# A change to a kernel

A Trainium2 kernel in raw Bass. Each change is traced through the code before it is run; then its result is given, and at the end why.

## The inputs

From the reference program:

~~~python
kernel_name = 'mk_gnn_resnorm_d4_gnn_r32_4f6c92'
~~~

The reference program's inputs, by name, type and shape:

~~~text
x: float32 [50000, 128]
src: int32 [25000]
dst: int32 [25000]
edge_attr_64: float32 [25000, 64]
L0_gnn_W1: float32 [128, 64]
L0_gnn_al1: float32 [4, 16]
L0_gnn_ar1: float32 [4, 16]
L0_gnn_b1: float32 [64]
L0_gnn_W2: float32 [64, 128]
L0_gnn_al2: float32 [1, 128]
L0_gnn_ar2: float32 [1, 128]
L0_gnn_b2: float32 [128]
L1_gnn_W: float32 [128, 128]
L1_gnn_b: float32 [128]
L2_gnn_W1: float32 [192, 128]
L2_gnn_b1: float32 [128]
L2_gnn_W2: float32 [128, 128]
L2_gnn_b2: float32 [128]
L2_gnn_Wm: float32 [128, 128]
L2_gnn_bm: float32 [128]
L2_gnn_Wx: float32 [128, 128]
L2_gnn_bx: float32 [128]
L2_gnn_Ws: float32 [128, 128]
L2_gnn_bs: float32 [128]
L3_gnn_W: float32 [128, 128]
L3_gnn_att: float32 [1, 256]
L3_gnn_bias: float32 [128]
~~~

## The kernel

This version passes the check below. Parts that the changes do not touch are left out, as marked.

~~~python
from contextlib import ExitStack
import concourse.bass as bass
from concourse import mybir
F32 = mybir.dt.float32
BF16 = mybir.dt.bfloat16
F16 = mybir.dt.float16
I32 = mybir.dt.int32
U32 = mybir.dt.uint32
U8 = mybir.dt.uint8
ALU = mybir.AluOpType
ACT = mybir.ActivationFunctionType
X = mybir.AxisListType.X
P = 128
N, E, F = 50000, 25000, 128
HEADS, HID = 4, 16
HF = HEADS * HID
FW = HF + HEADS
XW = FW + 3
PW = XW + HEADS
HW = HF + 2
EF = 64
GT = 4
GE = GT * P
NG = -(-E // GE)
NT = NG * GT
CH = 2 * P
HI = -(-N // P)
NQ = NT * P // CH
EP = NT * P
GA = (NG + 1) // 2
GB = NG - GA
TA, EA = GA * GT, GA * GE
QA = EA // CH
RING = 4
BODIES = NG // RING
NJ = N // P
NTAIL = N - NJ * P
NQD = 2 * NG
NC = NQD * GT
CN = 5
# ... lines 41 to 43 left out
NR = (NT * FW + 2 * GE) // GE
# ... lines 45 to 49 left out
assert NG % RING == 1 and NQ * 2 == NT and NJ == (NQD - 1) * GT + 2
def program(nc, x, src, dst, ea, W1, al1, ar1, b1, W2, al2, ar2, b2, L1W, L1b,
            M1, m1, M2, m2, Mm, bm, Mx, bx, Ms, bs, W3, att, b4, out):
    def dram(name, shape, dt=F32):
        return nc.dram_tensor(name, shape, dt, kind="Internal").ap()
# ... lines 55 to 70 stand in the diff
        def sb(name, shape, dt=F32):
            return ctx.enter_context(nc.sbuf_tensor(name, shape, dt))
        def sem(name):
            return ctx.enter_context(nc.semaphore(name))
        bank = [ctx.enter_context(nc.psum_tensor(f"bank{n}", [P, 512], F32)) for n in range(8)]
        ident = sb("ident", [P, P])
# ... lines 77 to 79 left out
        W2_s = sb("W2_s", [HF + 1, F])
        W2x = sb("W2x", [HF, HF + 2])
# ... lines 82 to 101 left out
        hrow = sb("hrow", [P, HW])
        iota = sb("iota", [P, HI], F16)
        pcol = sb("pcol", [P, 1])
        hpad = sb("hpad", [P, 1])
        dlo = sb("dlo", [P, NT])
        dhi = sb("dhi", [P, NT])
        shi = sb("shi", [P, NT])
# ... lines 109 to 114 stand in the diff
        cv = sb("cv", [P, 10, CH])
        first = sb("first", [P, CH])
        last = sb("last", [P, CH])
        contb = sb("contb", [P, 2, CH], U8)
        keepf = sb("keepf", [P, CH])
# ... lines 120 to 122 left out
        head = sb("head", [P, CH])
# ... lines 124 to 126 left out
        linkf = sb("linkf", [P, NQ])
        linkb = sb("linkb", [P, NQ])
        linkfp = sb("linkfp", [P, NQ])
        linkbp = sb("linkbp", [P, NQ])
        endd = sb("endd", [P, 2])
        cont = sb("cont", [P, EP], U8)
        idx = sb("idx", [P, 4, NT + 8], I32)
        SRC, DST, FIRST, HID = range(4)
        X1I, X3I = DST, HID
        lastR = sb("lastR", [P, NT])
        invR = sb("invR", [P, NT])
        big = sb("big", [P, NT * FW + 2 * GE])
        feat = big[:, 0:NT * FW].rearrange("p (t f) -> p t f", f=FW)
        def part(start, n):
            return big[:, start * GE:start * GE + n]
# ... lines 142 to 151 left out
        xload = sb("xload", [P, 2, GT, F])
        xloadf = xload[:, :, :, :].rearrange("p r t f -> p r (t f)")
        ring = sb("ring", [P, RING, 2, GT, F])
# ... lines 155 to 164 left out
        before, after, raw, tmpw = zz[:, 0:NQ], zz[:, NQ:2 * NQ], zz[:, 2 * P:3 * P], zz[:, 3 * P:4 * P]
# ... lines 166 to 182 left out
        est = sb("est", [P, NT, 2])
        ecov = sb("ecov", [P, NT, CN])
        alpha3, found = dlo[:, :], dhi
# ... lines 186 to 191 left out
        logit, own = feat[:, :, HF:HF + 1], feat[:, :, HF + 1]
        alpha = sb("alpha", [P, NT, HEADS])
        logit4, own4 = alpha[:, :, 1:2], alpha[:, :, 2]
        carry = sb("carry", [P, 4, HEADS])
        R1 = G
        bnd = hidt[:, 0:1].bitcast(I32)
        bndf = hidt[:, 1:2]
        spare = ring[:, 3, 1, :, :].rearrange("p t f -> p (t f)")
        W2d, crow, cB = spare[:, 0:2 * HW], spare[0:HEADS, 2 * HW:2 * HW + P], spare[:, 400:401]
# ... lines 201 to 206 stand in the diff
        ohlo = [xloadf.rearrange("p r e -> p (r e)").bitcast(BF16)[:, n * GE:(n + 1) * GE].rearrange("p (c n) -> p c n", n=P)
                for n in range(4)]
# ... lines 209 to 217 left out
        cvf = cv[:, :, :].rearrange("p n c -> p (n c)")
        etemps = [cvf[:, n * NT:(n + 1) * NT] for n in range(4)]
        ntemps = [cvf[:, 4 * NT + n * NC:4 * NT + (n + 1) * NC] for n in range(4)]
# ... lines 221 to 225 left out
        rload = ring[:, :, 1]
# ... lines 227 to 235 left out
        def S(name):
            return sem_of(shared(name)[0])
        SHARED = {
# ... lines 239 to 245 stand in the diff
            "mm": (1, {"a": 1, "b": 1, "d": 1, "e": 1, "h": 1}),
            "z": (1, {"c": 1, "d": 1, "e": 1, "f": 1, "h": 1}),
# ... lines 248 to 281 left out
        def need(eng, name, n, per=1):
            if n > 0:
                wait(eng, name, n * per)
# ... lines 285 to 304 left out
        def slot_done(eng, name, i, j, per, lag=0):
            n = i + 1 - lag
            if isinstance(n, int) and n <= 0:
                return
            wait(eng, f"{name}{j}", n * per)
        class Chain:
# ... lines 311 to 313 left out
            def do(self, ins):
                ins.then_inc(S("dve_chain"), 1)
                Chain.done += 1
                return ins
            def hold(self):
                self.eng.wait_ge(S("dve_chain"), Chain.done)
            def link(self, ins):
                self.do(ins)
                self.hold()
        def four(g):
            return bass.ds(g * GT, GT)
# ... lines 325 to 358 left out
        def prep_loads(eng, half):
            eng.wait_ge(S("pads"), 1)
            for to, frm in (edges[:4], edges[4:])[half]:
                eng.dma_start(to, frm).then_inc(S("edges"), 16)
            if half:
                for n, frm in ((SRC, src), (DST, dst)):
                    eng.dma_start(idx[:, n, GT:GT + RING * GT], frm[0:RING * GE].rearrange("(c p) -> p c", p=P),
                                  allow_slow_non_contiguous=True).then_inc(S("idx0"), 16)
            for to, frm in loads[half::2]:
                eng.dma_start(to, frm).then_inc(S("weights"), 16)
        def prep_sync(sp):
            prep_loads(sp, 0)
            sp.wait_ge(S("srclo"), 1)
            sp.dma_start(srclo_d.rearrange("(q c) -> q c", c=CH), srclo[0:NQ, :]).then_inc(S("srclo_out"), 16)
            sp.wait_ge(S("cont_made"), 2)
            sp.dma_start(cont_d[0, :].rearrange("(q c) -> q c", c=CH), contb[0:NQ, 0, :]).then_inc(S("cont_out"), 16)
            sp.dma_start(cont_d[1, :].rearrange("(q c) -> q c", c=CH), contb[0:NQ, 1, :]) \
                .then_inc(S("cont_out"), 16)
            sp.wait_ge(S("cont_out"), 32)
            for n in range(2):
                k = (EA, EP - EA)[n]
                sp.dma_start(cont[n * HF:(n + 1) * HF, 0:k], cont_d[0, n * EA:n * EA + k].partition_broadcast(HF)) \
                    .then_inc(S("cont_in"), 16)
            sp.wait_ge(S("srclo_out"), 16)
            sp.wait_ge(S("hrow"), 1)
# ... lines 384 to 389 stand in the diff
            nc.gpsimd.iota(iota_i[:], [[1, HI]], base=0, channel_multiplier=0).then_inc(S("iotas"), 1)
# ... lines 391 to 396 stand in the diff
            nc.gpsimd.memset(after, 1.0).then_inc(made, 1)
            pool.wait_ge(made, 4)
            nc.gpsimd.affine_select(out=tri, in_=tri, compare_op=ALU.is_ge, fill=0.0, base=0,
                                    pattern=[[1, P]], channel_multiplier=-1).then_inc(made, 1)
            nc.gpsimd.affine_select(out=ident[:], in_=ident[:], compare_op=ALU.not_equal, fill=1.0, base=0,
                                    pattern=[[-1, P]], channel_multiplier=1).then_inc(made, 1)
            nc.gpsimd.affine_select(out=before, in_=before, compare_op=ALU.is_gt, fill=0.0, base=0,
                                    pattern=[[1, NQ]], channel_multiplier=-1).then_inc(made, 1)
            nc.gpsimd.affine_select(out=after, in_=after, compare_op=ALU.is_gt, fill=0.0, base=0,
                                    pattern=[[-1, NQ]], channel_multiplier=1).then_inc(made, 1)
        def prep_tensor(pe):
            pe.wait_ge(S("shapes"), 8)
            pe.wait_ge(S("prep_dve"), PREP_DVE["ends"])
            nc.tensor.transpose(bank[5][0:NQ, 0:NQ], cv[0:NQ, 1, 0:1].to_broadcast([NQ, NQ]), ident[0:NQ, 0:NQ])
            nc.tensor.transpose(bank[5][0:NQ, P:P + NQ], cv[0:NQ, 1, CH - 1:CH].to_broadcast([NQ, NQ]),
                                ident[0:NQ, 0:NQ]).then_inc(S("prep_pe"), 1)
            pe.wait_ge(S("prep_dve"), PREP_DVE["links"])
            nc.tensor.matmul(bank[6][0:NQ, 0:1], linkf[0:NQ, :], cv[0:NQ, 6, CH - 1:CH], start=True, stop=True)
            nc.tensor.matmul(bank[6][0:NQ, 1:2], linkb[0:NQ, :], cv[0:NQ, 7, 0:1],
                             start=True, stop=True).then_inc(S("prep_pe"), 1)
            pe.wait_ge(S("prep_dve"), PREP_DVE["tomake"])
            for m in range(5):
                if m % 2 == 0 and m:
                    pe.wait_ge(S("torow"), m)
                for r in range(2):
                    ins = nc.tensor.transpose(bank[m % 2][:, r * P:r * P + NQ],
                                              rowsrc[m][0:NQ, r * P:(r + 1) * P], ident[0:NQ, 0:NQ])
                ins.then_inc(S("rowps"), 1)
            pe.wait_ge(S("torow"), 5)
            pe.wait_ge(S("weights"), 16 * LOADS)
            nc.tensor.transpose(bank[0][:, 0:P], raw, ident[:])
            nc.tensor.transpose(bank[0][:, P:2 * P], W3_s[:], ident[:]).then_inc(S("prep_pe"), 1)
            pe.wait_ge(S("prep_dve"), PREP_DVE["biasc"])
            for n in range(4):
                ins = nc.tensor.transpose(bank[1][:, n * P:(n + 1) * P], biasc[:, n, :], ident[:])
            ins.then_inc(S("prep_pe"), 1)
            nc.tensor.transpose(bank[7][:, 0:P], bias[:, 2, :], ident[:]).then_inc(S("prep_pe"), 1)
# ... lines 434 to 442 left out
            nc.tensor.matmul(bank[4][:, 0:HW], hcol, W2x[:, 0:HW], start=True, stop=True).then_inc(S("prep_pe"), 1)
        rowsrc = [cv[:, 0, :], cv[:, 2, :], cv[:, 4, :], last, cv[:, 5, :]]
        raw4 = [msg[:, 0, n, :] for n in range(4)]
        def prep_vector(v):
            c = Chain(v)
            for t in (e_src, e_dst, e_prev, e_next):
                c.do(v.memset(t[:], 0 if t is e_src else N))
            c.hold()
# ... lines 451 to 457 stand in the diff
            c.do(v.tensor_copy(rc1[:], rc_i[:]))
            for t in (cross, ecov):
# ... lines 460 to 463 left out
            for n, t in ((0, e_src), (1, e_dst), (8, e_prev), (9, e_next)):
                c.do(v.tensor_copy(cv[:, n, :], t[:]))
            c.do(v.tensor_scalar(lo_i[:], e_src[:], P - 1, None, ALU.bitwise_and))
            c.hold()
            v.tensor_copy(srclo, lo_i[:]).then_inc(S("srclo"), 1)
            q = slice(0, NQ)
            v.sem_inc(S("prep_dve"), 1)
            c.do(v.tensor_tensor(first[:], cv[:, 1, :], cv[:, 8, :], ALU.not_equal))
            c.do(v.tensor_tensor(last[:], cv[:, 1, :], cv[:, 9, :], ALU.not_equal))
            v.tensor_tensor(contb[:, 0, :], cv[:, 1, :], cv[:, 8, :], ALU.is_equal).then_inc(S("cont_made"), 1)
            v.tensor_tensor(contb[:, 1, :], cv[:, 1, ::-1], cv[:, 9, ::-1], ALU.is_equal).then_inc(S("cont_made"), 1)
            c.hold()
            c.do(v.tensor_scalar(keepf[:], first[:], -1.0, 1.0, ALU.mult, ALU.add))
            c.do(v.tensor_scalar(keepb[:], last[:], -1.0, 1.0, ALU.mult, ALU.add))
            c.hold()
            c.do(v.memset(keepf[:, 0:1], 0.0))
            c.do(v.memset(keepb[:, CH - 1:CH], 0.0))
            c.do(v.tensor_scalar(head[:], cv[:, 1, :], cv[:, 1, 0:1], None, ALU.is_equal))
            c.do(v.tensor_scalar(tail[:], cv[:, 1, :], cv[:, 1, CH - 1:CH], None, ALU.is_equal))
            c.hold()
# ... lines 484 to 508 left out
            for m in range(5):
                v.wait_ge(S("rowps"), m + 1)
                to = idx[:, m, GT:GT + NT] if m < 3 else (lastR if m == 3 else invR)[:, :]
                q0 = RING * GT // 2 if m < 2 else 0
                to = to.rearrange("p (q r) -> p r q", r=2)[:, :, q0:]
                v.tensor_copy(to, bank[m % 2][:, 0:2 * P].rearrange("p (r q) -> p r q", r=2)[:, :, q0:NQ]) \
                    .then_inc(S("torow"), 1)
            v.wait_ge(S("torow"), 5)
# ... lines 517 to 539 left out
            c.hold()
# ... lines 541 to 547 left out
            c.hold()
# ... lines 549 to 557 left out
            c.do(v.tensor_scalar(b1c[:, 2:3], b1c[:, 0:1], 0.0, None, ALU.max))
            v.wait_ge(S("b1exp"), 1)
            c.hold()
# ... lines 561 to 567 stand in the diff
                c.do(v.tensor_scalar(cols_i[n], idx[:, kind, GT:GT + NT], by, None, op))
            c.hold()
            for to, frm in ((dlo, cols_i[0]), (dhi, cols_i[1]), (shi, cols_i[2])):
                c.do(v.tensor_copy(to[:], frm))
            c.do(v.tensor_scalar(hpad[:], pcol[:], float(EP + 1), None, ALU.add))
            c.hold()
# ... lines 574 to 580 left out
        def gather(pool, to, table, kind, g, done):
            for c in range(GT):
                nc.gpsimd.indirect_dma_start(
                    to(c), None, table, bass.IndirectOffsetOnAxis(ap=idx[:, kind, (g + 1) * GT + c:(g + 1) * GT + c + 1].bitcast(U32), axis=0)
                ).then_inc(done, 16)
        def scatter(pool, frm, table, kind, g, done):
            for c in range(GT):
                nc.gpsimd.indirect_dma_start(
                    table, bass.IndirectOffsetOnAxis(ap=idx[:, kind, (g + 1) * GT + c:(g + 1) * GT + c + 1].bitcast(U32), axis=0), frm(c), None,
                    bounds_check=N - 1, oob_is_err=False).then_inc(done, 16)
# ... lines 591 to 598 left out
        def norm_var(v, tag):
            def stage(i, j):
                count(v, tag + "_bn", i, j)
                pause(v)
                for k in range(GT):
                    ins = v.bn_aggr(mv[:, 0, k, :], stats[:, k, :])
                ins.then_inc(S(tag + "_var"), 1)
            return stage
# ... lines 607 to 634 left out
        Q = slice(0, NQ)
        def softmax_tensor(pe, turn, nh, lg, work, spread, own=None):
            ee, fs, bs_ = work[3], work[4], work[5]
            fm, bm_ = work[1], work[2]
            if spread is not None:
                kind = spread[0]
                link = linkf if kind is first else linkb
                at = slice(CH - 1, CH) if kind is first else slice(0, 1)
# ... lines 643 to 689 left out
        def softmax_vector(v, turn, nh, work, spread, guard, to):
# ... lines 691 to 749 left out
            c.hold()
            v.sem_inc(S("sm_sum"), 1)
            if spread is None:
# ... lines 753 to 758 left out
                c.hold()
                v.sem_inc(S("half_dve"), 1)
            c.link(v.tensor_tensor(flat(tot), flat(fs), flat(ee), ALU.subtract))
            c.link(v.tensor_tensor(flat(tot), flat(tot), flat(bs_), ALU.add))
            v.wait_ge(S("sm_sumcarry"), turn + 1)
            c.link(v.tensor_copy(carry[Q, 2, 0:nh], bank[6][Q, 0:nh]))
            c.link(v.tensor_copy(carry[Q, 3, 0:nh], bank[6][Q, nh:2 * nh]))
            for n, edge in ((2, head), (3, tail)):
                for h in range(nh):
                    c.do(v.scalar_tensor_tensor(tot[Q, h, :], edge[Q, :], carry[Q, n, h:h + 1], tot[Q, h, :],
                                                ALU.mult, ALU.add))
                c.hold()
            if guard:
                c.link(v.tensor_scalar(flat(tot), flat(tot), guard, None, ALU.add))
            c.link(v.reciprocal(flat(fs), flat(tot)))
            c.link(v.tensor_tensor(flat(ee), flat(ee), flat(fs), ALU.mult))
# ... lines 775 to 781 stand in the diff
                                              ident[0:nh, 0:nh].unsqueeze(2).to_broadcast([nh, nh, HF // nh]), ALU.mult,
                                              ALU.mult))
                v.sem_inc(S("half_dve"), 1)
            v.wait_ge(S("sm_back"), turn + 1)
            for r in range(2):
                c.do(v.tensor_copy(to.rearrange("p (q r) h -> p r h q", r=2)[:, r, :, :],
                                   bank[r][:, 0:nh * NQ].rearrange("p (h q) -> p h q", h=nh)))
            c.hold()
        def softmax_scalar(a, turn, nh, work):
            a.wait_ge(S("sm_centred"), turn + 1)
            nc.scalar.activation(work[3][Q].rearrange("p h c -> p (h c)"), work[0][Q].rearrange("p h c -> p (h c)"),
                                 ACT.Exp).then_inc(S("sm_exp"), 1)
        xmain = x[0:NJ * P, :].rearrange("(p j) f -> p j f", p=P)
        omain = out[0:NJ * P, :].rearrange("(p j) f -> p j f", p=P)
        def quad_load(sp, q, to, done):
            if q < NQD - 1:
                sp.dma_start(to, xmain[:, q * GT:(q + 1) * GT, :]).then_inc(done, 32)
            else:
                sp.dma_start(to[:, 0:2, :], xmain[:, NJ - 2:NJ, :]).then_inc(done, 16)
                sp.dma_start(to[0:NTAIL, 2, :], x[NJ * P:N, :]).then_inc(done, 16)
        def quad_store(sp, q, frm, done):
            if q < NQD - 1:
                sp.dma_start(omain[:, q * GT:(q + 1) * GT, :], frm).then_inc(done, 32)
            else:
                sp.dma_start(omain[:, NJ - 2:NJ, :], frm[:, 0:2, :]).then_inc(done, 16)
                sp.dma_start(out[NJ * P:N, :], frm[0:NTAIL, 2, :]).then_inc(done, 16)
        def quad_in(eng, q):
            eng.wait_ge(S(f"dq{q % DQ}"), 32 * (q // DQ + 1))
        def a_pool(pool):
            def step(i, j):
# ... lines 812 to 814 left out
                if g == RING:
                    pool.wait_ge(S("torow"), 2)
# ... lines 817 to 845 left out
        def a_tensor(pe):
            def hist_add(g):
                need(pe, "hist_oh", g + 1)
                for c in range(GT):
                    t = GT * g + c
                    k = min(P, E - t * P)
                    ins = nc.tensor.matmul(bank[1][:, 0:HI], ohlo[g % 4][0:k, c, :], ohhi[g % 4][0:k, c, :],
                                           start=t == 0, stop=t == NT - 1)
                ins.then_inc(S("hist_mm"), 1)
            def stat_turn(q):
                quad_in(pe, q)
                need(pe, "n_dxT", q)
# ... lines 858 to 868 stand in the diff
                                           start=True, stop=True)
                ins.then_inc(S("n_dmm"), 1)
            def turn(g):
                for n in range(2):
# ... lines 873 to 877 left out
                    for c in range(GT):
                        ins = nc.tensor.transpose(bank[2 + n][:, c * P:(c + 1) * P], ring[:, g % RING, n, c, :],
                                                  ident[:])
                    ins.then_inc(S("a_tr"), 1)
            def project(g):
# ... lines 883 to 885 left out
                for c in range(GT):
                    o = bank[6 + s][:, c * PW:(c + 1) * PW]
                    nc.tensor.matmul(o[:, 0:XW], xT[:, s, 0, c * P:(c + 1) * P], W1x[:], start=True, stop=True)
                    ins = nc.tensor.matmul(o[:, XW:PW], xT[:, s, 1, c * P:(c + 1) * P], W1r[:], start=True, stop=True)
                ins.then_inc(S("a_mm"), 1)
            for g in range(NG + 1):
                if g < NG:
                    hist_add(g)
                    stat_turn(2 * g)
                    turn(g)
                    products(2 * g)
# ... lines 897 to 901 left out
        def a_scalar(a):
            def stat_columns(q):
                need(a, "n_dtr", q + 1)
                need(a, "n_dmm", q - 1)
                nc.scalar.activation(dxT[:, q % 2, :], bank[0][:], ACT.Copy).then_inc(S("n_dxT"), 1)
            def columns(g):
                s, j = g % 2, g % RING
                need(a, "a_mm", g - 1)
                for n in range(2):
# ... lines 911 to 914 left out
                    nc.scalar.activation(xT[:, s, n, :], bank[2 + n][:], ACT.Copy).then_inc(S("a_xT"), 1)
            def feats(g):
                need(a, "a_mm", g + 1)
                o = bank[6 + g % 2][:, 0:GT * PW].rearrange("p (c f) -> p c f", f=PW)
                nc.scalar.activation(feat[:, four(g), :], o[:, :, 0:FW], ACT.Copy)
                nc.scalar.activation(ecov[:, four(g), 0:3], o[:, :, FW:XW], ACT.Copy)
                nc.scalar.activation(alpha[:, four(g), :], o[:, :, XW:PW], ACT.Copy).then_inc(S("a_feat"), 1)
# ... lines 922 to 930 left out
        def a_vector(v):
            def build(n):
                s = n % 4
                need(v, "hist_mm", n - 3)
                for c in range(GT):
                    t = GT * n + c
                    v.tensor_scalar(ohlo[s][:, c, :], iota[:, 0:P], dlo[:, t:t + 1], None, ALU.is_equal)
                    ins = v.tensor_scalar(ohhi[s][:, c, :], iota[:], dhi[:, t:t + 1], None, ALU.is_equal)
                ins.then_inc(S("hist_oh"), 1)
            def seen(g):
                gathered(v, "a", g, GT * 16)
                need(v, "a_agg", g)
                for k in range(GT):
                    v.bn_stats(stats[:, k, :], ring[:, g % RING, 0, k, :])
# ... lines 945 to 949 left out
            def moments(g):
# ... lines 951 to 953 left out
                for k in range(2 * GT):
                    ins = v.bn_aggr(stat[:, 2 * GT * g + k, :], stats[:, GT + k, :])
# ... lines 956 to 961 stand in the diff
            c = Chain(v)
            c.do(v.tensor_copy(bndf, bnd))
# ... lines 964 to 969 stand in the diff
                if g < NG:
                    seen(g)
                    if g + 2 < NG:
                        build(g + 2)
                    moments(g)
# ... lines 975 to 980 left out
            v.tensor_tensor(feat[:, :, HF:FW], feat[:, :, HF:FW], alpha[:], ALU.add)
# ... lines 982 to 1099 left out
        def rows_of_biases(v):
            ch = Chain(v)
            def step():
                for t in range(GT):
                    for k, n in ((0, 1), (1, 2), (2, 3), (3, None), (4, 0)):
                        row = ones[0:32, :] if n is None else biasc[0:32, n, :]
                        at = ident[0:32, CN * t + k:CN * t + k + 1]
# ... lines 1107 to 1113 left out
        RATES = (3, 7, 11, 15, 19)
        def b_vector(v):
# ... lines 1116 to 1138 left out
            extra = dict(zip(RATES, [edge[0], map_table(v), edge[1], rows_of_biases(v), edge[2]]))
# ... lines 1140 to 1196 left out
        def b_scalar(a):
# ... lines 1198 to 1207 left out
            def rows(j):
# ... lines 1209 to 1211 left out
                    for k in range(n):
                        wait(a, f"b_out{2 * s + k}", 16 * (j // 2))
# ... lines 1214 to 1223 stand in the diff
                if j < GA:
                    split(j)
                if j >= 2:
                    rows(j - 2)
                if j in extra:
# ... lines 1229 to 1257 stand in the diff
                need(pool, "c_hid", g + 1)
                need(pool, "c_copy", g + 1 - RING)
                gather(pool, lambda c: ring[:, j, 0, c, 0:HW], hidden_e, HID, g, S(f"c_in{j}"))
            at_tiles(step)
        sx = xTf[:, 0:2 * GE].rearrange("p (s e) -> p s e", s=2)
        def local_tensor(pe):
            def factors(g):
                need(pe, "s_ecT", g)
                nc.tensor.transpose(bank[6][0:GT * CN, 0:P], ecov[:, four(g), :].rearrange("p t k -> p (t k)"),
                                    ident[:]).then_inc(S("s_tr"), 1)
            def local(g):
# ... lines 1269 to 1272 left out
                nc.tensor.matmul(bank[5 + 2 * s][:], ident[:], rload[:, g % RING].rearrange("p t f -> p (t f)"), start=True, stop=False)
# ... lines 1274 to 1276 left out
        def local_scalar(a):
            def factors(g):
                need(a, "s_tr", g + 1)
                need(a, "s_mm", g - 3)
                nc.scalar.activation(hcT[g % 4], bank[6][0:GT * CN, 0:P], ACT.Copy).then_inc(S("s_ecT"), 1)
# ... lines 1282 to 1290 left out
        def local_store(sp, g):
            need(sp, "s_row", g + 1)
            sp.dma_start(edge_row(x3s_e, g), sx[:, g % 2, :]).then_inc(S(f"s_out{g % 2}"), 16)
# ... lines 1294 to 1320 left out
        def node_sum(v, q, to, b):
            need(v, "o_mm", q + 1)
            need(v, "o_x", q + 1)
            v.tensor_tensor(to, b[:].rearrange("p (t f) -> p t f", f=F), to, ALU.add).then_inc(S("o_row"), 1)
        def c_vector(v):
            ch = Chain(v)
            LEAD = 3
            def hot(n):
                v.wait_ge(S(f"slb{n % 4}"), 16 * (n // 4 + 1))
                need(v, "look_mm", GT * (n - 2))
                v.tensor_scalar(oht[n % 3], slb[n % 4], pcol[:], None, ALU.is_equal).then_inc(S("look_oh"), 1)
# ... lines 1332 to 1357 left out
            extra = {8: node[0], 17: node[1], 26: node[2], 35: node[3], 36: scaled}
# ... lines 1359 to 1363 left out
            for g in range(NG):
# ... lines 1365 to 1370 left out
                if g in extra:
                    extra[g]()
            one, x1i = cv[:, 4, 0:NT], cv[:, 5, 0:NT]
            ch.link(v.tensor_scalar(one, found[:], 0.0, None, ALU.is_equal))
            ch.link(v.tensor_tensor(x1i, one, rc1[:], ALU.mult))
            ch.link(v.scalar_tensor_tensor(idx[:, X1I, GT:GT + NT], x1i, -1.0, found[:], ALU.add, ALU.add))
# ... lines 1377 to 1388 stand in the diff
                slot_done(a, "c_out", g // RING, g % RING, 16, 1)
                norm_apply(z[:, g % 2], outr[:, g % RING], est[:, four(g), :]).then_inc(S("c_row"), 1)
# ... lines 1391 to 1397 stand in the diff
            factors, local = local_scalar(a)
            for g in range(NG + 3):
# ... lines 1400 to 1407 left out
                if g in extra:
                    extra[g]()
# ... lines 1410 to 1480 left out
        def attend_pool(pool, tag, table, kind, rev):
            def step(i, j):
                g = RING * i + j
                count(pool, tag + "_row", i, j)
                scatter(pool, lambda c: outr[:, j, c, :], table, kind, NG - 1 - g if rev else g, S(f"{tag}_sc{j}"))
            at_tiles(step)
            for j in range(RING):
                wait(pool, f"{tag}_sc{j}", GT * 16 * (BODIES + (j == 0)))
        def linear_sync(sp, tag, table, to, rev, used, more=None, also=()):
# ... lines 1490 to 1494 left out
            def rows(i, j):
# ... lines 1496 to 1502 left out
            def store(i, j):
                g = RING * i + j
                count(sp, tag + "_row", i, j)
                sp.dma_start(edge_row(to, NG - 1 - g if rev else g), outf[:, j, :]).then_inc(S(f"{tag}_out{j}"), 16)
# ... lines 1507 to 1518 left out
        def e_tensor(pe):
# ... lines 1520 to 1534 left out
            def edges(i, j):
# ... lines 1536 to 1539 left out
                for c in range(GT):
                    ins = nc.tensor.transpose(bank[6 + s][0:EF, c * P:(c + 1) * P], e_ea[:, j, c, :], ident[:])
                ins.then_inc(S("e_eatr"), 1)
            def back(i, j):
# ... lines 1544 to 1547 left out
                for c in range(GT):
                    ins = nc.tensor.transpose(bank[4 + s][:, c * P:(c + 1) * P], outr[:, j, c, :], ident[:])
# ... lines 1550 to 1552 left out
        e_eaT = [t[0:EF] for t in (dqf[:, 0, :], dqf[:, 1, :], dqf[:, 2, :], xTf[:, 2 * GE:3 * GE])]
        e_xT = [dqf[:, 3, :], dqf[:, 4, :], xTf[:, 0:GE], xTf[:, GE:2 * GE]]
        def e_turn_sync(sp):
# ... lines 1556 to 1561 stand in the diff
                full = n // P
                sp.dma_start(e_ea[:, j, 0:full, :], ea[base:base + full * P, :].rearrange("(c p) f -> p c f", p=P)) \
                    .then_inc(S(f"e_xs{j}"), 16 if n % P else 32)
                if n % P:
                    sp.dma_start(e_ea[0:n % P, j, full, :], ea[base + full * P:E, :]).then_inc(S(f"e_xs{j}"), 16)
# ... lines 1567 to 1569 left out
            def rows(i, j):
                need(sp, "e_xT", RING * i + j + 1)
                sp.dma_start(x2T_e[RING * i + j], e_xT[j]).then_inc(S(f"e_xo{j}"), 16)
            return (-2, load), (2, edges), (5, rows)
        def e_vector(v):
# ... lines 1575 to 1585 left out
            def add_bias(i, j):
                s = j % 2
# ... lines 1588 to 1596 stand in the diff
                norm_sqrt(a, "e", i, j)
                count(a, "e_st", i, j)
                need(a, "e_xtr", RING * i + j + 1 - RING)
                norm_apply(z[:, s], outr[:, j], rn[:, s]).then_inc(S("e_row"), 1)
            def edges(i, j):
# ... lines 1602 to 1606 left out
                nc.scalar.activation(e_eaT[j], bank[6 + s][0:EF, :], ACT.Copy).then_inc(S("e_eaT"), 1)
            def back(i, j):
# ... lines 1609 to 1613 left out
                nc.scalar.activation(e_xT[j], bank[4 + s][:], ACT.Copy).then_inc(S("e_xT"), 1)
            pipeline(a, [(1, edges), (2, step), (4, back)])
        f_x = ring[:, :, 0].rearrange("p s t f -> p s (t f)")
        f_ea = ring[0:EF, :, 1].rearrange("p s t f -> p s (t f)")
        def reverse_masks(sp, to):
            sp.dma_start(to.rearrange("p (q c) -> p q c", c=CH),
                         cont_d[1, :].rearrange("(q c) -> q c", c=CH)[::-1, :].partition_broadcast(P)) \
                .then_inc(S("cont_in"), 16)
        def f_sync(sp):
# ... lines 1623 to 1628 left out
            def store(i, j):
                g = NG - 1 - (RING * i + j)
                count(sp, "f_row", i, j)
                sp.dma_start(edge_row(x3_e, g), outf[:, j, :]).then_inc(S(f"f_out{j}"), 16)
# ... lines 1633 to 1665 left out
        def f_scalar(a):
# ... lines 1667 to 1676 left out
            def means(i, j):
# ... lines 1678 to 1681 left out
                for c in range(GT):
                    ins = nc.scalar.activation(zA[:, s, c, :], f_rows(s, c)[:, 0:F], ACT.Copy,
# ... lines 1684 to 1690 left out
            def root(i, j):
                norm_sqrt(a, "f", i, j)
# ... lines 1693 to 1699 stand in the diff
        def f_vector(v):
            def scale(i, j):
# ... lines 1702 to 1735 left out
            def residual(i, j):
# ... lines 1737 to 1740 left out
                for n in range(2):
                    rows = bank[4 + s + 2 * n][:].rearrange("p (t n f) -> p t n f", t=2, n=2)[:, :, 1, :]
# ... lines 1743 to 1746 left out
        def g_pool(pool):
            def step(i, j):
                g = RING * i + j
                to = g_rows(g)
# ... lines 1751 to 1757 left out
        def g_vector(v):
            c = Chain(v)
            def step(g):
# ... lines 1761 to 1770 left out
                v.tensor_copy(logit4[:, four(g), 0], dots[:, 0:GT, 1]).then_inc(S("g_dot"), 1)
# ... lines 1772 to 1783 left out
        def g_tensor(pe):
            def factors(q):
# ... lines 1786 to 1788 left out
                nc.tensor.transpose(bank[q % 2][0:GT * CN, 0:P], node_factors(q), ident[:]).then_inc(S("o_tr"), 1)
            def rows(q):
# ... lines 1791 to 1799 left out
        def g_scalar(a):
            for q in range(QC, NQD):
# ... lines 1802 to 1804 left out
                nc.scalar.activation(ecT[q % 4], bank[q % 2][0:GT * CN, 0:P], ACT.Copy).then_inc(S("o_cT"), 1)
# ... lines 1806 to 1843 left out
        def _(sp):
# ... lines 1845 to 1864 left out
            linear_sync(sp, "h", x3_e, None, True, "_z", xs_e)
            barrier(sp)
        @block.gpsimd
        def _(pool):
# ... lines 1869 to 1875 left out
            barrier(pool)
            barrier(pool)
# ... lines 1878 to 1884 stand in the diff
            attend_pool(pool, "h", out, FIRST, True)
            barrier(pool)
        @block.tensor
        def _(pe):
# ... lines 1889 to 1892 left out
            softmax_tensor(pe, 0, HEADS, feat[:, :, HF:FW], wide, None)
# ... lines 1894 to 1897 left out
            softmax_tensor(pe, 1, 1, logit[:, :, 0:1], slim, (last,), own)
            barrier(pe)
            attend_tensor(pe, "d", HF, W2_s, 0)
# ... lines 1901 to 1907 left out
            softmax_tensor(pe, 2, 1, logit4, slim, (first,), own4)
# ... lines 1909 to 1977 left out
~~~

## The check

Each version is built for the chip and then run in the instruction-level simulator with its race detector on. The run must end, and the outputs must be finite and agree with the reference within bounds. A version can fail by a data race, a semaphore race, a deadlock, NaN or inf, wrong values, a read of memory that it has not written, or a refusal by the build. The simulator fills memory that was never written with NaN and refuses most reads of bytes that still belong to an earlier tile.

## Change 1, to the kernel above

~~~diff
--- before.py
+++ after.py
@@ -55,16 +55,15 @@
     hidden_e = dram("hidden_e", (EP + P, HW))
     srclo_d = dram("srclo_d", (EP,), BF16)
     x1_t = dram("x1_t", (2 * EP, F))
-    x3_t = dram("x3_t", (N + EP, F))
+    x3_t = dram("x3_t", (2 * EP, F))
     xd_e = dram("xd_e", (NG, P, GT * F))
     xsrc_e = dram("xsrc_e", (NG, P, GT * F))
     x1_e = x1_t[0:EP, :].rearrange("(g p c) f -> g p (c f)", p=P, c=GT)
     x1s_e = x1_t[EP:2 * EP, :].rearrange("(g p c) f -> g p (c f)", p=P, c=GT)
-    x3s_e = x3_t[N:N + EP, :].rearrange("(g p c) f -> g p (c f)", p=P, c=GT)
-    x3_n = x3_t[0:N, :]
+    x3_e = x3_t[0:EP, :].rearrange("(g p c) f -> g p (c f)", p=P, c=GT)
+    x3s_e = x3_t[EP:2 * EP, :].rearrange("(g p c) f -> g p (c f)", p=P, c=GT)
     x2T_e = dram("x2T_e", (NG, P, GE))
     eaT_e = dram("eaT_e", (NG, EF, GE))
-    x3_e = dram("x3_e", (NG, P, GT * F))
     xs_e = dram("xs_e", (NG, P, GT * F))
     cont_d = dram("cont_d", (2, EP), U8)
     with ExitStack() as ctx:
@@ -109,6 +108,7 @@
         table = sb("table", [P, 2, HI], BF16)
         rc1 = sb("rc1", [P, NT])
         hidt = sb("hidt", [P, GT])
+        oddp = sb("oddp", [P, 1])
         DBt = sb("DB", [P, GT, F])
         DB, tri = DBt[0:32], DBt[:, 0, :]
         wmean = sb("wmean", [P, 4])
@@ -201,6 +201,9 @@
         mal = ring[:, 2, 1, :, :].rearrange("p t f -> p (t f)")[:, 0:TA * HEADS].rearrange("p (t h) -> p t h", h=HEADS)
         spans = cv[:, 9, 0:TA]
         own2 = big[:, 0:2 * TA * FW].rearrange("p (a t f) -> p a t f", a=2, f=FW)[:, :, :, HF + 1]
+        firstpos = cv[:, 4, 0:2 * TA]
+        firstpos2 = firstpos.rearrange("p (a t) -> p a t", a=2)
+        srcfirst = feat[:, :, HF + 2]
         brow = xlast[0:1, 0:GE]
         zf, Gf = (t.rearrange("p s e -> p (s e)") for t in (z[:, :, :, :].rearrange("p s t f -> p s (t f)"), G[:, :, :]))
         xTf = xT[:, :, :, :].rearrange("p s n e -> p (s n e)")
@@ -239,7 +242,7 @@
             "in": (4, {"a": GT * 16, "c": GT * 16, "e": GT * 16, "g": GT * 16}),
             "out": (4, {"a": 16, "b": 16, "c": 16, "d": 16, "e": 16, "f": 16, "g": 16}),
             "xs": (4, {"e": 32, "f": 32, "h": 16}),
-            "sc": (4, {"f": GT * 16, "h": GT * 16}),
+            "sc": (4, {"h": GT * 16}),
             "ld": (4, {"c": 16, "d": 16, "e": 16, "g": 16, "h": 16}),
             "tr": (1, {"a": 2, "b": 1, "d": 1, "e": 1, "h": 1}),
             "scan": (1, {"b": 1, "d": 1, "e": 1, "h": 1}),
@@ -384,6 +387,7 @@
             sp.dma_start(hidden_e[EP:EP + P, :], hrow[:]).then_inc(S("hrow_out"), 16)
         iota_i, pcol_i, lo_i = part(6, HI).bitcast(I32), part(7, 1).bitcast(I32), part(8, CH).bitcast(I32)
         rc_i = part(12, NT).bitcast(I32)
+        pos_i, odd_i = part(13, CH).bitcast(I32), part(14, 1).bitcast(I32)
         cols_i = [part(9 + n, NT).bitcast(I32) for n in range(3)]
         def prep_pool(pool):
             made = S("shapes")
@@ -391,6 +395,8 @@
             nc.gpsimd.iota(pcol_i[:], [[P, 1]], base=0, channel_multiplier=1).then_inc(S("iotas"), 1)
             nc.gpsimd.iota(rc_i[:].rearrange("p (g c) -> p g c", c=GT), [[GE, NG], [1, GT]], base=EP + 1,
                            channel_multiplier=GT).then_inc(S("iotas"), 1)
+            nc.gpsimd.iota(pos_i[:].rearrange("p (r c) -> p r c", r=2), [[1, 2], [GT, P]], base=0,
+                           channel_multiplier=CH).then_inc(S("iotas"), 1)
             nc.gpsimd.memset(tri, 1.0).then_inc(made, 1)
             nc.gpsimd.memset(ident[:], 0.0).then_inc(made, 1)
             nc.gpsimd.memset(before, 1.0).then_inc(made, 1)
@@ -451,7 +457,11 @@
             v.memset(e_prev[0:1, 0:1], -1).then_inc(S("pads"), 1)
             c.do(v.memset(idx[:, :, 0:GT], 0))
             c.do(v.memset(idx[:, :, GT + NT:], 0))
-            v.wait_ge(S("iotas"), 3)
+            v.wait_ge(S("iotas"), 4)
+            c.link(v.tensor_scalar(odd_i, pcol_i, 1, None, ALU.bitwise_and))
+            c.do(v.memset(hrow[:, HF + 1:HW], 0.0))
+            c.link(v.tensor_scalar(oddp[:], odd_i, float(2 - CH), None, ALU.mult))
+            c.do(v.tensor_scalar(cv[:, 3, :], pos_i[:], oddp[:], None, ALU.add))
             c.do(v.memset(table[:], 0.0))
             c.do(v.tensor_copy(iota[:], iota_i[:]))
             c.do(v.tensor_copy(pcol[:], pcol_i[:]))
@@ -561,7 +571,7 @@
             c.link(v.scalar_tensor_tensor(b1c[:, 3:4], b1c[:, 3:4], -1.0, b1c[:, 2:3], ALU.add, ALU.add))
             v.tensor_scalar(hcol, ones[0:HF, :], b1c[0:HF, 3:4], None, ALU.mult).then_inc(S("hcol"), 1)
             v.wait_ge(S("prep_pe"), PREP_PE["hrow0"])
-            v.tensor_copy(hrow[:], bank[4][:, 0:HW]).then_inc(S("hrow"), 1)
+            v.tensor_copy(hrow[:, 0:HF + 1], bank[4][:, 0:HF + 1]).then_inc(S("hrow"), 1)
             v.wait_ge(S("idx0"), 32)
             for n, kind, op, by in ((0, DST, ALU.bitwise_and, P - 1), (1, DST, ALU.logical_shift_right, 7),
                                     (2, SRC, ALU.logical_shift_right, 7)):
@@ -775,7 +785,7 @@
             v.sem_inc(S("sm_alpha"), 1)
             if spread is None:
                 v.wait_ge(S("half_pe"), 2)
-                v.wait_ge(S("b_zero"), 2)
+                v.wait_ge(S("b_zero"), 1)
                 c.link(v.tensor_copy(carry[0:nh, 0, 0:1], bank[5][0:nh, 0:1]))
                 c.link(v.scalar_tensor_tensor(crow[:, HF:P].rearrange("p (h d) -> p h d", h=nh),
                                               bank[4][0:nh, 0:HF].rearrange("p (h d) -> p h d", h=nh), carry[0:nh, 0, 0:1],
@@ -858,11 +868,24 @@
                 for k in range(GT):
                     ins = nc.tensor.transpose(bank[0][:, k * P:(k + 1) * P], dq[:, q % DQ, k, :], ident[:])
                 ins.then_inc(S("n_dtr"), 1)
+            def first_carry():
+                pe.wait_ge(S("torow"), 6)
+                nc.tensor.matmul(bank[4][Q, P:P + 1], linkf[Q, :], cv[Q, 5, CH - 1:CH], start=True, stop=True) \
+                    .then_inc(S("rowps"), 1)
+            def first_turn():
+                pe.wait_ge(S("torow"), 7)
+                for r in range(2):
+                    ins = nc.tensor.transpose(bank[4][:, (1 + r) * P:(1 + r) * P + NQ], cv[Q, 6, r * P:(r + 1) * P],
+                                              ident[Q, Q])
+                ins.then_inc(S("rowps"), 1)
+            extra = {4: first_carry, 8: first_turn}
             def products(q):
                 g, h = q // 2, q % 2
                 need(pe, "n_dxT", q + 1)
                 if h == 0:
                     need(pe, "n_dots", g - 1)
+                    if g in extra:
+                        extra[g]()
                 for k in range(GT):
                     at = 4 * (GT * h + k)
                     ins = nc.tensor.matmul(bank[4 + g % 2][:, at:at + 4], dxT[:, h, k * P:(k + 1) * P], bT[:],
@@ -956,6 +979,8 @@
                 ins.then_inc(S("a_agg"), 1)
             def dots_in(g):
                 need(v, "n_dmm", 2 * g + 2)
+                if g in extra:
+                    extra[g]()
                 v.tensor_copy(cross[:, 2 * GT * g:2 * GT * (g + 1), 0:4],
                               bank[4 + g % 2][:, 0:8 * GT].rearrange("p (k n) -> p k n", n=4)) \
                     .then_inc(S("n_dots"), 1)
@@ -964,6 +989,20 @@
             c.do(v.tensor_copy(spans, idx[:, DST, GT:GT + TA]))
             c.hold()
             c.link(v.tensor_scalar(spans, spans, bndf, None, ALU.is_equal))
+            def first_scan():
+                c.link(v.tensor_tensor(cv[Q, 4, :], first[Q, :], cv[Q, 3, :], ALU.mult))
+                v.tensor_tensor_scan(cv[Q, 5, :], keepf[Q, :], cv[Q, 4, :], 0.0, ALU.mult, ALU.add) \
+                    .then_inc(S("torow"), 1)
+            def first_join():
+                v.wait_ge(S("rowps"), 6)
+                c.link(v.tensor_copy(carry[Q, 0, 0:1], bank[4][Q, P:P + 1]))
+                v.scalar_tensor_tensor(cv[Q, 6, :], head[Q, :], carry[Q, 0, 0:1], cv[Q, 5, :], ALU.mult, ALU.add) \
+                    .then_inc(S("torow"), 1)
+            def first_rows():
+                v.wait_ge(S("rowps"), 7)
+                c.link(v.tensor_copy(firstpos[:, 0:NT].rearrange("p (q r) -> p r q", r=2),
+                                     bank[4][:, P:3 * P].rearrange("p (r q) -> p r q", r=2)[:, :, Q]))
+            extra = {0: first_scan, 4: first_join, 8: first_rows}
             build(0)
             build(1)
             for g in range(NG + 1):
@@ -1214,10 +1253,10 @@
                 to = outf[:, 2 * s:2 * s + n, 0:GT * HW].rearrange("p a (t f) -> p a t f", f=HW)
                 for k in range(2):
                     ps = b_rows(j, k)[:, 0:4 * HW].rearrange("p (t a f) -> p a t f", t=2, f=HW)
-                    ins = nc.scalar.activation(to[:, :, 2 * k:2 * k + 2, :], ps[:, 0:n], ACT.Copy)
-                ins.then_inc(S("b_row"), 1)
-                need(a, "b_row", j + 1)
-                nc.scalar.activation(own2[:, 0:n, j * GT:(j + 1) * GT], to[:, :, :, HF + 1], ACT.Copy)
+                    nc.scalar.activation(to[:, :, 2 * k:2 * k + 2, 0:HF + 1], ps[:, 0:n, :, 0:HF + 1], ACT.Copy)
+                    nc.scalar.activation(own2[:, 0:n, j * GT + 2 * k:j * GT + 2 * k + 2], ps[:, 0:n, :, HF + 1], ACT.Copy)
+                nc.scalar.activation(to[:, :, :, HF + 1], firstpos2[:, 0:n, j * GT:(j + 1) * GT], ACT.Copy) \
+                    .then_inc(S("b_row"), 1)
             root = rates_scalar(a, 3, "e", etemps)
             extra = {RATES[0]: root[0], RATES[2]: root[1], RATES[4]: root[2]}
             for j in range(GA + 2):
@@ -1229,29 +1268,17 @@
                     extra[j]()
         def b_pool(pool):
             nc.gpsimd.memset(spare[:, :], 0.0).then_inc(S("b_zero"), 1)
-            nc.gpsimd.memset(xload[:], 0.0).then_inc(S("b_zero"), 1)
         def b_sync(sp):
-            sp.wait_ge(S("b_zero"), 2)
+            sp.wait_ge(S("b_zero"), 1)
             for n in range(2):
                 sp.dma_start(W2d[n * HF:(n + 1) * HF, n * HW:(n + 1) * HW], W2x[:]).then_inc(S("b_w2"), 16)
-            main = x3_n[0:NJ * P, :].rearrange("(p j) f -> p j f", p=P)
-            rows = xload[:, :, :, :].rearrange("p r t f -> p (r t) f")
-            def fill(k):
-                at = k * 2 * GT
-                n = min(2 * GT, NJ - at)
-                sp.dma_start(main[:, at:at + n, :], rows[:, 0:n, :]).then_inc(S("b_fill"), 16)
-            for k in range(NG // 2):
-                fill(k)
-            sp.dma_start(x3_n[NJ * P:N, :], rows[0:NTAIL, 0, :]).then_inc(S("b_fill"), 16)
             for j in range(GA):
                 need(sp, "b_row", j + 1)
                 for n in range(2 if j < GB else 1):
                     sp.dma_start(hidden_row(n * GA + j), outf[:, 2 * (j % 2) + n, 0:GT * HW]) \
                         .then_inc(S(f"b_out{2 * (j % 2) + n}"), 16)
-                fill(NG // 2 + j)
             for j in range(RING):
                 wait(sp, f"b_out{j}", 16 * len(range(j, NG, RING)))
-            sp.wait_ge(S("b_fill"), 16 * (NG + 1))
         def c_pool(pool):
             def step(i, j):
                 g = RING * i + j
@@ -1377,12 +1404,9 @@
         def x3_indices(v):
             c = Chain(v)
             one, x3i = cv[:, 4, 0:NT], cv[:, 5, 0:NT]
-            c.do(v.tensor_scalar(one, found[:], 0.0, None, ALU.is_equal))
-            c.do(v.tensor_scalar(x3i, rc1[:], float(N - EP - 1), None, ALU.add))
-            c.hold()
-            c.link(v.tensor_tensor(x3i, x3i, idx[:, SRC, GT:GT + NT], ALU.subtract))
-            c.link(v.tensor_tensor(x3i, x3i, one, ALU.mult))
-            c.link(v.tensor_tensor(idx[:, X3I, GT:GT + NT], x3i, idx[:, SRC, GT:GT + NT], ALU.add))
+            c.link(v.tensor_scalar(one, found[:], 0.0, None, ALU.is_equal))
+            c.link(v.scalar_tensor_tensor(x3i, rc1[:], -1.0, one, ALU.add, ALU.mult))
+            v.tensor_tensor(idx[:, X3I, GT:GT + NT], x3i, srcfirst, ALU.add).then_inc(S("torow"), 1)
         def c_scalar(a):
             def apply(g):
                 need(a, "c_z", g + 1)
@@ -1391,7 +1415,7 @@
             def copy(g):
                 gathered(a, "c", g, GT * 16)
                 nc.scalar.activation(feat[:, four(g), 0:HF], ring[:, g % RING, 0, :, 0:HF], ACT.Copy)
-                nc.scalar.activation(logit[:, four(g), 0], ring[:, g % RING, 0, :, HF], ACT.Copy) \
+                nc.scalar.activation(feat[:, four(g), HF:HF + 3:2], ring[:, g % RING, 0, :, HF:HW], ACT.Copy) \
                     .then_inc(S("c_copy"), 1)
             nroot = rates_scalar(a, 4, "n", ntemps)
             extra = {8: nroot[0], 17: nroot[1], 26: nroot[2], 35: nroot[3]}
@@ -1556,6 +1580,7 @@
             def load(i, j):
                 g = RING * i + j
                 if g == 2 * RING:
+                    sp.wait_ge(S("torow"), 8)
                     reverse_masks(sp, contr)
                 need(sp, "e_eatr", g - 3)
                 base, n = g * GE, min(GE, E - g * GE)
@@ -1588,9 +1613,10 @@
                 count(v, "e_zp", i, j)
                 v.tensor_tensor(z[:, s], z[:, s], bias[:, 1:2, :].to_broadcast([P, GT, F]), ALU.add) \
                     .then_inc(S("e_z"), 1)
+            x3_indices(v)
             pipeline(v, [(0, scanning(v, "e", P)), (2, norm_rate(v, "e")), (1, residual),
                          (2, norm_shift(v, "e", True)), (1, add_bias), (2, norm_mask(v)), (1, norm_stats(v, "e")),
-                         (1, norm_var(v, "e"))], [lambda: x3_indices(v)])
+                         (1, norm_var(v, "e"))])
         def e_scalar(a):
             def step(i, j):
                 s = j % 2
@@ -1693,7 +1719,6 @@
             def apply(i, j):
                 s = j % 2
                 count(a, "f_st", i, j)
-                slot_done(a, "f_sc", i, j, GT * 16, 1)
                 slot_done(a, "f_out", i, j, 16, 1)
                 norm_apply(z[:, s], outr[:, j], rn[:, s]).then_inc(S("f_row"), 1)
             pipeline(a, [(-1, relu), (0, message), (3, apply), (0, columns), (2, means), (2, root)])
@@ -1878,7 +1903,6 @@
             barrier(pool)
             e_pool(pool)
             barrier(pool)
-            attend_pool(pool, "f", x3_n, FIRST, True)
             barrier(pool)
             g_pool(pool)
             barrier(pool)
~~~

### Trace

1. Hunks in order.
- `x3_t` becomes `(2 * EP, F)`. `x3_e` and `x3s_e` are its halves, and `x3_n` goes.
- New `oddp`; new views `firstpos` (cv 4), `srcfirst` (feat column HF+2), `pos_i`, `odd_i` (parts 13 and 14).
- `"sc"` loses `"f"`.
- A fourth iota; prep vector writes `odd_i`, `oddp`, `cv[:, 3]` and the last `hrow` column. The hrow copy shrinks.
- `b_zero` waits drop to 1.
- Phase a: `first_carry` and `first_turn` on PE (bank 4), three hooks on vector; `rowps` goes to 7, `torow` to 7.
- `b_scalar` writes firstpos into hidden column HF+1. The zero fill of x3 goes.
- `x3_indices` is rewritten, runs first in e and raises `torow` to 8; sync waits for 8.
- `copy` takes two columns. f's scatter and its wait go.

2. Position arithmetic. Edge e = 256q + 128r + p should map to row 512(q//2) + 4p + 2(q%2) + r of `(g p c)`. The iota gives 256q + r + 4p. For q=0 and q=2 that is already right. For q=1, r=0, p=0 it gives 256, the row wanted is 2, and `oddp` adds 2-256 = -254, giving 2. For q=97: 24832-254 = 24578 = 512·48+2. Values stay below 2^24, so fp32 is exact.

3. Prep hazards. `v.wait_ge(S("iotas"), 4)` covers the new iota. `c.link` on `odd_i` precedes `oddp`, which is linked before `cv[:, 3]`. The hrow memset is a `c.do`, held by later `c.hold()` lines long before `S("hrow")`, so the DMA sees it. part(14) starts at 7168 of 14352 columns, within `big`. Whether left-out prep lines use parts 13, 14 or cv 3 is not visible.

4. Segment carry. cv 4 = first·pos; `keepf` is 0 at firsts and column 0, so the scan holds the segment's first position, or 0 where the segment began on an earlier row. `linkf` applied to the last column of cv 5 fetches it, and `head` adds it, the same structure as prep's use of cv 6. Middle rows wholly inside one segment contribute 0, so a sum over linked rows counts the start once. `linkf`'s construction is left out.

5. Does the phase-a handshake close? `dots_in(0)` runs `first_scan`: torow 6 (prep left 5). PE `products(8)` (g=4) first needs n_dots 3, then torow 6, and writes bank 4 column 128: rowps 6. Vector's `dots_in(4)` needs n_dmm 10, then rowps 6, and writes cv 6: torow 7. PE `products(16)` (g=8) needs n_dots 7 and torow 7, transposes to bank 4 columns 128 to 353: rowps 7. Vector's `dots_in(8)` copies them. Each wait is met by an earlier turn, so there is no cycle.

6. Is bank 4 shared at one moment? At g=4, n_dots 3 proves `dots_in(2)`, the previous bank 4 reader, complete. When vector reads in `dots_in(4)`, n_dmm 10 says `products(8)` and `(9)` are done, and `products(10)` goes to bank 5. `products(12)` needs n_dots 5, which follows vector's hooked read. At g=8 the same holds through n_dots 7 and 9. Zero-region clearing does not erase data, by the Trainium skill's PSUM page, and nothing accumulates here.

7. cv reuse. `first_join` reads cv 5 without a hold on the scan; the scan's own increment released PE, whose rowps 6 vector awaited, so that read is ordered. Overwriting cv 4 and 5 is safe from prep's transposes, since vector awaited torow 5, itself downstream of rowps 5. `first_rows` overwrites cv 4 after the scan completed.

8. Does firstpos survive to phase b? It spans cv flat columns 1024 to 1223. `etemps` reach 4·196 = 784. `ntemps` span 784 to 2352 and do overlap, but the printed user is `rates_scalar(a, 4, "n", ntemps)` in c, after firstpos is consumed. Lines for `map_table` and `wide` are left out; `spans` in cv 9 also must live from a to the half softmax.

9. Phase b shapes. n is 2 for j<24 and 1 at j=24. firstpos2 has 100 tiles per half; the largest read is 100+96 = 196 = NT, all written. `to[..., 0:HF+1]` plus column HF+1 fill all 66 columns. Only the last ACT instruction increments b_row; ScalarE's queue is strict FIFO by the Trainium skill's PSUM page, and engine-attached increments fire on completion, so earlier PSUM reads and writes precede it. own2 is now filled directly from PSUM with [P, n, 2] on both sides.

10. Gathered value. `copy` writes `HF:HF+3:2`, columns 64 and 66, from two ring columns. Column 65 is `own` and untouched. For a missing source the gathered row is the hrow pad, whose column HF+1 is memset to 0.

11. Index values. found = 0: x3i = rc1-1 = EP + g·512 + 4p + c, the x3s_e row, plus srcfirst 0. Otherwise x3i = 0 plus the first row. This is the row that the reverse pass in f used to scatter by FIRST. Both halves are fully written (49 groups each), so the removed zero fill leaves no unwritten row that is gathered.

12. srcfirst lifetime. `big` must stay intact until vector's first work in e. d reads feat. In e the mask load, `reverse_masks(sp, contr)`, now waits torow 8, incremented by the last instruction of `x3_indices`. Vector reaches it with nothing blocking before. The final write lacks a hold, but sync waits for it and meets the later barrier, so g's gathers are ordered. Whether other e buffers lie over feat is in left-out lines.

13. Removed waits. b_zero has one increment left and both waits ask 1. The f scatter, its `"sc"` entry and the `f_sc` wait go together; barriers on pool remain in number. x3_e is now gathered in g: f_sync's closing waits are left out; its stores still raise `f_out`, with slot waits in `apply`. `edge_row(x3_e, g)` sees the same (g, p, c f) shape.

14. Legality. Int32 AND on vector, fp32 pointer scalar, a PSUM read with one PSUM input, transposes of [98, 128] to [128, 98] with `ident[Q, Q]`: all fit. The one new SBUF tensor, `oddp`, holds 4 bytes per partition.

15. Weighing: every visible wait closes and the index arithmetic is exact. The riskiest access is the bank 4 use inside phase a, closed by `need(pe, "n_dots", g - 1)` ahead of `extra[g]()`. The next is srcfirst in feat, closed by the torow 8 wait. Residual doubt lies in left-out aliases of cv 3, cv 4 and `big`. A pass is expected.

Verdict before the run: it passes the check (chance of passing: 77 in 100).

### Result

The version passed the check. It also gave the right result on a Trainium2 chip.

## Why change 1 passed

A near version failed with a data race:

~~~text
PsumBankConflict: PSUM bank conflict (core 0): DVE READ(bank4) and the earlier PE WRITE(bank4) both use PSUM bank 4, partitions 0-31, and nothing orders them: the earlier instruction is PE instruction #129 and engine DVE is only synchronized with PE instructions through #128.
Prior Instruction I-6785 :  PE Matmult wait:S[torow]>=6 out=[dt.float32@bank4_set+128:[[512, 98], [1, 1]]] in=[dt.float32@cv_set+1535:[[2560, 98], [1, 1]], dt.float32@linkf_set:[[98, 98], [1, 98]]] start_tensor_calc=True stop_tensor_calc=True tile_size=(128, 128) tile_position=(0, 0)  update:S[rowps]++1
[cut]
~~~

From that version to this one (the hunks that bear on the fault; one other is left out):

~~~diff
--- before.py
+++ after.py
@@ -869,4 +869,15 @@
                     ins = nc.tensor.transpose(bank[0][:, k * P:(k + 1) * P], dq[:, q % DQ, k, :], ident[:])
                 ins.then_inc(S("n_dtr"), 1)
+            def first_carry():
+                pe.wait_ge(S("torow"), 6)
+                nc.tensor.matmul(bank[4][Q, P:P + 1], linkf[Q, :], cv[Q, 5, CH - 1:CH], start=True, stop=True) \
+                    .then_inc(S("rowps"), 1)
+            def first_turn():
+                pe.wait_ge(S("torow"), 7)
+                for r in range(2):
+                    ins = nc.tensor.transpose(bank[4][:, (1 + r) * P:(1 + r) * P + NQ], cv[Q, 6, r * P:(r + 1) * P],
+                                              ident[Q, Q])
+                ins.then_inc(S("rowps"), 1)
+            extra = {4: first_carry, 8: first_turn}
             def products(q):
                 g, h = q // 2, q % 2
@@ -874,4 +885,6 @@
                 if h == 0:
                     need(pe, "n_dots", g - 1)
+                    if g in extra:
+                        extra[g]()
                 for k in range(GT):
                     at = 4 * (GT * h + k)
@@ -899,18 +912,5 @@
                     ins = nc.tensor.matmul(o[:, XW:PW], xT[:, s, 1, c * P:(c + 1) * P], W1r[:], start=True, stop=True)
                 ins.then_inc(S("a_mm"), 1)
-            def first_carry():
-                pe.wait_ge(S("torow"), 6)
-                nc.tensor.matmul(bank[4][Q, P:P + 1], linkf[Q, :], cv[Q, 5, CH - 1:CH], start=True, stop=True) \
-                    .then_inc(S("rowps"), 1)
-            def first_turn():
-                pe.wait_ge(S("torow"), 7)
-                for r in range(2):
-                    ins = nc.tensor.transpose(bank[4][:, (1 + r) * P:(1 + r) * P + NQ], cv[Q, 6, r * P:(r + 1) * P],
-                                              ident[Q, Q])
-                ins.then_inc(S("rowps"), 1)
-            extra = {3: first_carry, 7: first_turn}
             for g in range(NG + 1):
-                if g in extra:
-                    extra[g]()
                 if g < NG:
                     hist_add(g)
@@ -980,4 +980,6 @@
             def dots_in(g):
                 need(v, "n_dmm", 2 * g + 2)
+                if g in extra:
+                    extra[g]()
                 v.tensor_copy(cross[:, 2 * GT * g:2 * GT * (g + 1), 0:4],
                               bank[4 + g % 2][:, 0:8 * GT].rearrange("p (k n) -> p k n", n=4)) \
@@ -1003,8 +1003,8 @@
                 c.link(v.tensor_copy(firstpos[:, 0:NT].rearrange("p (q r) -> p r q", r=2),
                                      bank[4][:, P:3 * P].rearrange("p (r q) -> p r q", r=2)[:, :, Q]))
-            extra = {1: first_scan, 5: first_join, 9: first_rows}
+            extra = {0: first_scan, 4: first_join, 8: first_rows}
+            build(0)
+            build(1)
             for g in range(NG + 1):
-                if g in extra:
-                    extra[g]()
                 if g < NG:
                     seen(g)
~~~

The easiest place to break is bank 4 in phase a. `dots_in(g)` reads `bank[4 + g % 2]`, so `first_carry` and `first_turn` share bank 4 with the even-g products.

The line that keeps it right is `need(pe, "n_dots", g - 1)` ahead of `extra[g]()` in `products`. At g=4 it waits for n_dots 3, so `dots_in(2)` has finished reading bank 4; at g=8 it waits for n_dots 7, so `dots_in(6)` has. On the vector side the hook follows `need(v, "n_dmm", 2 * g + 2)`. At g=4 that is 10: `products(8)` and `products(9)` are complete, `products(10)` goes to bank 5, and `products(12)` needs n_dots 5.

The near version called `first_carry` at the top of PE turn 3. The message prints that matmul, I-6785, with `wait:S[torow]>=6`, which proves `first_scan` done but no vector work issued after it. The DVE read is not named; likely it is the `tensor_copy` of `dots_in(2)`, because `first_join` waits for rowps 6, which this matmul raises.

The rule is in the message, and the Trainium skill's PSUM page agrees: two engines on one bank and quadrant collide even at different columns. The near version on a chip: not run.

The trace in hindsight. Step 6 decided it: it put n_dots 3 and n_dots 7 before the two PE hooks and n_dmm 10 before the vector hook, exactly the ordering the near version lacked. Step 5's counts (torow 6 and 7, rowps 6 and 7) recount correctly.



Steps 3, 4, 8 and 12 left aliases of cv 3, cv 4 and `big`, and the building of `linkf`, to left-out lines. Step 12's "nothing blocking before" and step 13's f_sync closing waits also rest on such lines. The simulator pass settles these as far as the check tests them, and the chip run gave the right result.

To carry over. When extra PE work borrows columns of a PSUM bank that another loop alternates through, check that its write follows the wait for that bank's last reader, and that its read follows the wait for the bank's writers already released and comes before the next one is released; disjoint columns are not enough.
